# A change to a kernel

A Trainium2 kernel in raw Bass. Each change is traced through the code before it is run; then its result is given, and at the end why.

## The inputs

The reference program's inputs, by name, type and shape:

~~~text
L0_attn_x: float16 [4, 512, 512]
L0_attn_Wq: float16 [512, 512]
L0_attn_Wk: float16 [512, 128]
L0_attn_Wv: float16 [512, 128]
L0_attn_Wo: float16 [512, 512]
L0_ffn_SU_ug: float32 [512]
L0_ffn_SU_dp: float32 [2048]
L0_ffn_Wscale_ug: float32 [4096]
L0_ffn_Wscale_dp: float32 [512]
L0_ffn_W_up: float32 [2048, 512]
L0_ffn_W_gate: float32 [2048, 512]
L0_ffn_W_down: float32 [512, 2048]
L1_attn_Wq: float32 [384, 512]
L1_attn_Wk: float32 [384, 512]
L1_attn_Wv: float32 [384, 512]
L1_attn_Wo: float32 [512, 384]
L1_attn_Wb: float32 [6, 512]
L1_attn_Wa: float32 [6, 512]
L1_attn_Wg: float32 [384, 512]
L1_attn_conv_q: float32 [384, 4]
L1_attn_conv_k: float32 [384, 4]
L1_attn_conv_v: float32 [384, 4]
L1_attn_o_norm_w: float32 [64]
L1_attn_A_log: float32 [6]
L1_attn_dt_bias: float32 [6]
L1_ffn_up_weight: float32 [2048, 512]
L1_ffn_down_weight: float32 [512, 2048]
L1_ffn_up_scale: float32 [2048]
L1_ffn_down_scale: float32 [512]
L1_ffn_output_scale: float32 [1]
~~~

## The kernel

This version passes the check below. Parts that the changes do not touch are left out, as marked.

~~~python
import concourse.bass as bass
from concourse import mybir
from contextlib import ExitStack
F32 = mybir.dt.float32
F16 = mybir.dt.float16
I32 = mybir.dt.int32
ALU = mybir.AluOpType
ACT = mybir.ActivationFunctionType
AX = mybir.AxisListType
P = 128
B, T, D = 4, 512, 512
KT = D // P
TT = T // P
NT = B * TT
NH, NKV = 32, 8
G = NH // NKV
DH = D // NH
VW = 2 * DH
SC = G * TT
INTER = 2048
FT = INTER // P
UG = 2 * FT
NCH = UG // 4
RAISE = 16.0
NU = B * NKV
STEPS = SC // 2
BSTEPS = NKV * STEPS
LAG = 9
SLOTS = 4
OT = KT + 1
FFN_STEP = 32
DOWN_END = (8, 16, 24, 32)
# ... lines 33 to 43 stand in the diff
        b, m = t // BSTEPS, t % BSTEPS
        if t % STEPS == 0 and 0 < t <= NU * STEPS:
            order.append(("mT", t // STEPS - 1))
        if t % 16 == Q_STEP and t // 16 + 1 < NU // 2:
            order.append(("q", t // 16 + 1))
        if m == V_STEP and b + 1 < B:
            order.append(("v", b + 1))
        if m == K_STEP and b + 1 < B:
            order.append(("k", b + 1))
        if b and m in OUT_STEP:
            order.append(("wo", (b - 1) * TT + OUT_STEP.index(m)))
    return {k: n for n, k in enumerate(order)}
def layer0(nc, d, x1_dram):
    ctx = ExitStack()
    with ctx:
        def sb(name, shape, dt):
            return ctx.enter_context(nc.sbuf_tensor(name, shape, dt))
        def sem(name):
            return ctx.enter_context(nc.semaphore(name))
        bank = [ctx.enter_context(nc.psum_tensor(f"bank{i}", [P, 512], F32)) for i in range(8)]
        SA, SB, OB, GB, MISC = bank[0:2], bank[2:4], bank[4], bank[5:7], bank[7]
        ident = sb("ident", [P, P], F16)
# ... lines 66 to 71 stand in the diff
        wo = sb("wo", [P, KT, D], F16)
        ug_hi = sb("ug_hi", [P, KT, 2 * INTER], F16)
        ug_lo = sb("ug_lo", [P, KT, 2 * INTER], F16)
        dn = sb("dn", [P, FT, D], F32)
        su_raw = sb("su_raw", [P, KT], F32)
        sud = sb("sud", [P, FT], F32)
        sudn = sb("sudn", [P, FT], F32)
        wsc = sb("wsc", [P, UG], F32)
        wsd = sb("wsd", [P, D], F32)
        amax = sb("amax", [P, 1 + NCH], F32)
        amaxa = sb("amaxa", [P, 1 + NCH], F32)
        powr = sb("powr", [P, 1 + NCH], F32)
        invp = sb("invp", [P, 1 + NCH], F32)
        sun = sb("sun", [P, KT], F32)
        suc = sb("suc", [P, 2, KT], F32)
        usc = sb("usc", [P, UG], F32)
        gsc = sb("gsc", [P, FT], F32)
        hsc = sb("hsc", [P, FT], F32)
        xnT = sb("xnT", [P, KT, B * T], F16)
        st = sb("st", [P, NT, 6], F32)
        mv = sb("mv", [P, NT, 2], F32)
        sd = sb("sd", [P, NT], F32)
# ... lines 94 to 102 stand in the diff
        kst = sb("kst", [P, T], F16)
        qB = sb("qB", [P, 2, T], F16)
        mS = sb("mS", [P, 2, TT, P], F16)
        probs = sb("probs", [P, 2 * G, T], F16)
# ... lines 107 to 109 left out
        otok = sb("otok", [P, SC, 32], F16)
        oT = sb("oT", [P, OT, T], F16)
        tg = sb("tg", [P, T], F32)
        fd = sb("fd", [P, 2, D], F32)
# ... lines 114 to 157 stand in the diff
                sp.wait_ge(S["mb_took"], MB["k", b] + 1)
                if u < SLOTS:
                    sp.wait_ge(S["slots_set"], 2)
                else:
                    sp.wait_ge(S["sb_ps"], (u - SLOTS + 1) * SC)
                for j in range(G):
                    r = 64 * (u % 2) + DH * j
                    sp.dma_start(qs[32 * j:32 * j + DH, slot, :], qst[r:r + DH, u // 2 % 2, :]).then_inc(S[f"heads_in{slot}"], 16)
# ... lines 166 to 173 stand in the diff
                    tt = OUT_STEP.index(m)
                    n = b * TT + tt
                    if n >= 2:
# ... lines 177 to 181 left out
                    sp.wait_ge(S["x1_ready"], n + 1)
                    sp.dma_start(x1_dram[b, tt], x1[:, tt % 2, :]).then_inc(S[f"x1_out{tt % 2}"], 16)
            sp.wait_ge(S["x1_out0"], 16 * NT // 2)
# ... lines 185 to 213 stand in the diff
                v.tensor_scalar(amaxa[:, c:c + 1], amaxa[:, c:c + 1], 1e-30, None, ALU.max).then_inc(S["pow_a"], 1)
                v.wait_ge(S["pow_a"], 3 * c + 1)
                v.tensor_scalar(powr[:, c:c + 1].bitcast(I32), amaxa[:, c:c + 1].bitcast(I32), 0x7F800000, None,
                                ALU.bitwise_and).then_inc(S["pow_a"], 1)
                v.wait_ge(S["pow_a"], 3 * c + 2)
                v.reciprocal(invp[:, c:c + 1], powr[:, c:c + 1]).then_inc(S["pow_a"], 1)
                v.wait_ge(S["pow_a"], 3 * c + 3)
            v.tensor_reduce(amax[:, 0:1], su_raw[:, :], AX.X, ALU.max,
                            apply_absolute_value=True).then_inc(S["amax_ready"], 1)
            power_of_two(0)
# ... lines 224 to 286 stand in the diff
                qt, j = divmod(i, G)
                v.tensor_reduce(mS[:, u % 2, qt, 32 * j + DH:32 * j + DH + 1], SA[n % 2][:, :], AX.X,
                                ALU.max).then_inc(S["max_done"], 1)
            def q_aug(u):
                v.wait_ge(S["mb_full"], MB["mT", u] + 1)
                v.wait_ge(S[f"heads_in{u % SLOTS}"], 128 * (u // SLOTS + 1))
                if u >= 2:
                    v.wait_ge(S["sb_ps"], (u - 1) * SC)
                v.tensor_tensor(qB[:, u % 2, :], qs[:, u % SLOTS, :], MISC[:, :].bitcast(F16)[:, 0:T],
# ... lines 296 to 305 stand in the diff
                                       ALU.mult, ALU.mult).then_inc(S["gb_took"], 1)
            def to_tokens(u):
                v.wait_ge(S["pv_done"], (u + 1) * TT)
# ... lines 309 to 311 left out
            def divide(u):
                g = u % NKV
                v.wait_ge(S["o_free"], u + 1)
                v.reciprocal(rl[:, :].rearrange("p (c d) -> p c d", d=1), oblk[:, :, DH:DH + 1]).then_inc(S["rl_ready"], 1)
# ... lines 316 to 321 left out
            def to_features(u):
                pair = u // 2
                v.wait_ge(S["o_done"], u + 1)
                if pair >= OT:
# ... lines 326 to 333 stand in the diff
            def second_gate(n):
                v.wait_ge(S["th_ready"], n + 1)
                v.scalar_tensor_tensor(th[:, n % 2, :], th[:, n % 2, :], 1.0, fd[:, n % 2, :],
                                       ALU.add, ALU.mult).then_inc(S["g2_done"], 1)
            def gated(n):
                v.wait_ge(S["g2_done"], n + 1)
                v.wait_ge(S["mb_full"], MB["wo", n] + 1)
                v.scalar_tensor_tensor(fd[:, n % 2, :], MISC[:, :], 0.5, th[:, n % 2, :],
                                       ALU.mult, ALU.mult).then_inc(S["mb_took"], 1)
            def residual(n):
                v.wait_ge(S["mb_took"], MB["wo", n] + 1)
# ... lines 345 to 357 stand in the diff
                    up_mul((t - 2) // BSTEPS, ((t - 2) % BSTEPS - FFN_STEP) // 2)
                if t % STEPS == 0 and 0 < t <= NU * STEPS:
                    q_aug(t // STEPS - 1)
                if t % STEPS == 2 and 0 <= t // STEPS - 2 < NU:
# ... lines 362 to 370 left out
                if b and m - 1 in OUT_STEP:
                    gated((b - 1) * TT + OUT_STEP.index(m - 1))
                if b and m - 2 in OUT_STEP:
# ... lines 374 to 405 stand in the diff
                    for slot in range(SLOTS):
                        a.wait_ge(S[f"heads_in{slot}"], 128 * (b * NKV // SLOTS))
                a.activation(kst[:, :], MISC[:, :], ACT.Copy).then_inc(S["mb_took"], 1)
            def evict_q(i):
                a.wait_ge(S["mb_full"], MB["q", i] + 1)
# ... lines 411 to 413 left out
                a.activation(qst[:, i % 2, :], MISC[:, :], ACT.Copy).then_inc(S["mb_took"], 1)
            def evict_v(b):
                a.wait_ge(S["mb_full"], MB["v", b] + 1)
                if b >= 2:
                    a.wait_ge(S["pv_done"], (b - 1) * NKV * TT)
                a.activation(vaug[:, b % 2, :, :, 0:DH], MISC[:, :].rearrange("p (t g c) -> p t g c", t=TT, g=NKV),
                             ACT.Copy).then_inc(S["mb_took"], 1)
            def exps(n):
                a.wait_ge(S["sb_ps"], n + 1)
                if n >= 2 * G:
                    a.wait_ge(S["pv_done"], n // G - 1)
# ... lines 425 to 449 stand in the diff
                if t % 16 == Q_STEP + 1 and t // 16 + 1 < NU // 2:
                    evict_q(t // 16 + 1)
                if m == V_STEP + 1 and b + 1 < B:
                    evict_v(b + 1)
                if m == K_STEP + 1 and b + 1 < B:
                    evict_k(b + 1)
                if b and m - 1 in DOWN_END:
# ... lines 457 to 491 stand in the diff
                pe.wait_ge(S["mb_took"], MB["q", i])
                b, tile = divmod(i, KT)
                for kt in range(KT):
                    mm = pe.matmul(MISC[:, :], wq[:, kt, tile * P:(tile + 1) * P], xnb(b, kt), start=kt == 0, stop=kt == KT - 1)
                mm.then_inc(S["mb_full"], 1)
            def project_k(b):
                if b:
                    pe.wait_ge(S["mb_took"], MB["k", b])
# ... lines 500 to 502 left out
            def project_v(b):
                pe.wait_ge(S["mb_took"], MB["v", b])
                for tt in range(TT):
                    for kt in range(KT):
                        mm = pe.matmul(MISC[:, tt * P:(tt + 1) * P], xnT[:, kt, b * T + tt * P:b * T + (tt + 1) * P],
                                       wv[:, kt, :], start=kt == 0, stop=kt == KT - 1)
                mm.then_inc(S["mb_full"], 1)
            def project_o(n):
# ... lines 511 to 516 stand in the diff
                mm.then_inc(S["mb_full"], 1)
            def turn_maxima(u):
                pe.wait_ge(S["mb_took"], MB["mT", u])
                pe.wait_ge(S["max_done"], (u + 1) * SC)
                bk = MISC[:, :].bitcast(F16)
                for qt in range(TT):
                    mm = pe.transpose(bk[:, qt * P:(qt + 1) * P], mS[:, u % 2, qt, :], ident[:, :])
                mm.then_inc(S["mb_full"], 1)
            def score_a(n):
                u, i = divmod(n, SC)
                qt, j = divmod(i, G)
                pe.matmul(SA[n % 2][:, :], qs[32 * j:32 * j + 32, u % SLOTS, qt * P:(qt + 1) * P],
                          ks[32 * j:32 * j + 32, u % SLOTS, :], start=True, stop=True).then_inc(S["sa_ps"], 1)
# ... lines 530 to 534 left out
            def four_scores(t):
# ... lines 536 to 539 left out
                if second and (t - LAG) % STEPS == 0:
                    pe.wait_ge(S["mb_took"], MB["mT", (t - LAG) // STEPS] + 1)
# ... lines 542 to 551 left out
            def weigh(w):
# ... lines 553 to 557 left out
                if kt == 0 and g == 0:
                    pe.wait_ge(S["mb_took"], MB["v", b] + 1)
                for j in range(G):
                    mm = pe.matmul(OB[32 * j:32 * j + 32, :], vaug[:, b % 2, kt, g, :], probs[:, (G * w + j) % (2 * G), :],
# ... lines 562 to 571 stand in the diff
                mm = pe.matmul(GB[n % 2][:, :], w[:, kt, col:col + P], xnb(b, kt), start=r == 0, stop=r == 2 * KT - 1)
# ... lines 573 to 594 stand in the diff
                    if b < B and m >= FFN_STEP:
                        for r in range(KT * half, KT * half + KT):
                            ffn_mm(b, m - FFN_STEP, r)
                    if half == 0 and t % STEPS == 0 and 0 < t <= NU * STEPS:
                        turn_maxima(t // STEPS - 1)
                if t % 16 == Q_STEP and t // 16 + 1 < NU // 2:
                    project_q(t // 16 + 1)
                if m == V_STEP and b + 1 < B:
                    project_v(b + 1)
                if m == K_STEP and b + 1 < B:
                    project_k(b + 1)
# ... lines 606 to 617 left out
LEVELS = (4, 5, 6)
SYS = LH * NB
ORDER = (3, 4, 5, 0, 1, 2, 6, 7, 8)
# ... lines 621 to 625 left out
HT = 2048 // P
# ... lines 627 to 632 left out
        for tt in range(TT):
# ... lines 634 to 637 left out
        for tt in range(TT + 1):
# ... lines 639 to 655 left out
def layer1(nc, d, x1_dram, lt_dram, s_dram, t_dram, out_dram):
    VI, AI = bank_order()
    ctx = ExitStack()
    with ctx:
        def sb(name, shape, dt=F32):
            return ctx.enter_context(nc.sbuf_tensor(name, shape, dt))
        def sem(name):
            return ctx.enter_context(nc.semaphore(name))
# ... lines 664 to 668 left out
        ident, upto, after, ones = (cmat[:, i, :] for i in range(4))
# ... lines 670 to 676 left out
        up = sb("up", [P, KT, 2048], F16)
        down = sb("down", [P, HT, D], F16)
# ... lines 679 to 694 left out
        st = sb("l1_st", [P, TT, 6])
        mv = sb("l1_mv", [P, TT, 2])
        rs0 = sb("rs0", [P, TT])
        rs = sb("l1_rs", [P, TT])
# ... lines 699 to 716 left out
        def quadrants(i):
            half = big[:, i].rearrange("p h c -> p (h c)")
# ... lines 719 to 729 left out
        fd, th, sqf, ba = ca, ct, yT[:, 0, :], yT[0:2 * LH, 1, :]
# ... lines 731 to 757 left out
        S = {n: sem("l1_" + n) for n in sum(OWN.values(), []) + [
            "const", "w_in0", "w_in1", "wo_in", "up_in0", "up_in1", "dn_in0", "dn_in1",
            "turns", "m_h", "m_r", "m_a", "m_p", "un_r", "w1h_r", "w1l_r", "up_r", "down_r",
            "pads", "usn_r", "dsc_r", "negA_r", "onw_r"]}
# ... lines 762 to 772 left out
        def _(sp):
            def load_x(n):
                sp.dma_start(xb, x1_dram[n].rearrange("t p n -> p t n")).then_inc(S["xb_in"], 16)
            load_x(0)
            for i in range(2):
                sp.dma_start(wst[:, 2 * i:2 * i + 2], d["w1"][:, 2 * i:2 * i + 2]).then_inc(S[f"w_in{i}"], 16)
# ... lines 779 to 786 left out
            sp.dma_start(dnst[0], d["downw"][:, 0:HT // 2]).then_inc(S["dn_in0"], 16)
            sp.wait_ge(S["up_r"], 1)
            sp.dma_start(dnst[1], d["downw"][:, HT // 2:]).then_inc(S["dn_in1"], 16)
            sp.dma_start(wo1[:, :, :], d["wo1"]).then_inc(S["wo_in"], 16)
            for b in range(B):
# ... lines 792 to 810 left out
                for par in range(2):
                    sp.dma_start(ssol[par * SYS:(par + 1) * SYS],
                                 s_dram.rearrange("(s q h) (b i) -> q (h b) s i", s=2, q=2, i=BS)[par]).then_inc(S["s_in"], 16)
# ... lines 814 to 837 left out
            sp.wait_ge(S["out0"], 16 * B * TT // 2)
            sp.wait_ge(S["out1"], 16 * B * TT // 2)
        @block.gpsimd
        def _(pool):
# ... lines 842 to 844 left out
            def rsqrt_var(n):
                pool.wait_ge(S["rs0_r"], n + 1)
                pool.tensor_tensor(rs[:, :], rs0[:, :], expo[:, 0:TT], ALU.pow).then_inc(S["rs_r"], 1)
# ... lines 848 to 858 left out
            def hidden(b, ht):
# ... lines 860 to 863 left out
                pool.tensor_tensor(hid[:, 1, ht, :], r32s[ht % 2][:, :], hid[:, 0, ht, :], ALU.subtract).then_inc(S["hid_r"], 1)
# ... lines 865 to 926 left out
        def _(v):
# ... lines 928 to 981 left out
            for b in range(B):
# ... lines 983 to 987 left out
                def conv(m):
                    n = b * NM + m
                    v.wait_ge(S["a_took"], AI[b, "pre", m] + 1)
                    src, c, cm = pre[:, m % 2, :], cas[m % 3], ORDER[m]
# ... lines 992 to 1164 left out
                    v.scalar_tensor_tensor(fd[:, :], take("wo", tt)[:, :], 0.5, th[:, :], ALU.mult, ALU.mult).then_inc(S["v_took"], 1)
# ... lines 1166 to 1169 left out
        def _(a):
            def turn_x(n, kts):
                for kt in kts:
                    a.wait_ge(S["a_full"], AI[n, "xT", kt] + 1)
                    a.activation(xT[:, kt, :, :].rearrange("p a b -> p (a b)"), abank[AI[n, "xT", kt] % 3][:, :].bitcast(F16), ACT.Copy).then_inc(S["a_took"], 1)
# ... lines 1175 to 1298 left out
        def _(pe):
            pe.wait_ge(S["const"], 16 * 12)
            def turn_x(n, kts):
                for kt in kts:
                    past(pe, "a_took", AI[n, "xT", kt] - 2)
                    pe.wait_ge(S["xl_r"], (n + 1) * TT)
                    bk = abank[AI[n, "xT", kt] % 3][:, :].bitcast(F16)
                    for i, t in enumerate((xh, xl)):
                        for tt in range(TT):
                            mm = pe.transpose(bk[:, i * T + tt * P:i * T + (tt + 1) * P], t[:, tt, kt * P:(kt + 1) * P], ident16[:, :])
                    mm.then_inc(S["a_full"], 1)
            turn_x(0, range(KT))
            for b in range(B):
# ... lines 1312 to 1395 left out
                for tt in range(TT):
# ... lines 1397 to 1410 left out
                    if tt == 1:
                        bk = afill("sT")
                        pe.wait_ge(S["small_r"], b * 5 + 3)
                        pe.transpose(bk[0:TT * LH, 0:P], sn.rearrange("p t h -> p (t h)"), ident).then_inc(S["a_full"], 1)
# ... lines 1415 to 1427 left out
                for tt in range(TT + 1):
# ... lines 1429 to 1433 left out
                    def product_X(lv):
# ... lines 1435 to 1437 left out
                        else:
                            pe.wait_ge(S["v_took"], VI[b, "Y", tt, lv - 1] + 1)
# ... lines 1440 to 1449 left out
                    def products_Y(lv):
                        fill, full, E, qs = ((vfill, "v_full", E4, 2), (afill, "a_full", E5, 1))[lv - LEVELS[0]]
# ... lines 1452 to 1454 left out
                        else:
                            pe.wait_ge(S["v_took"], VI[b, "YT", tt, lv - 1] + 1)
                        pe.wait_ge(S["v_took"], VI[b, "X", tt, lv] + 1)
# ... lines 1458 to 1532 left out
                for tt in range(TT):
# ... lines 1534 to 1544 left out
                    if tt == 0:
                        turn_y(TT - 1)
                        pe.wait_ge(S["wo_in"], 16)
# ... lines 1548 to 1554 left out
def host_layout(i):
# ... lines 1556 to 1567 left out
    wo = a["L0_attn_Wo"].reshape(KT, 2, G, DH, D).transpose(0, 2, 1, 3, 4)
    o["wo"] = c(rows(wo.reshape(D, D)))
    ug = np.concatenate([a["L0_ffn_W_up"], a["L0_ffn_W_gate"]], 0).T
# ... lines 1571 to 1593 left out
    o["blocks"] = c((r[:, None] % HD // BS == np.arange(HD)[None, :] // BS).astype(np.float32))
    o["hsel"] = c((np.arange(P)[:, None] // HD == np.arange(2)[None, :]).astype(np.float32))
    o["ident16"] = np.eye(P, dtype=np.float16)
    had = np.array([[1.0]], np.float32)
# ... lines 1598 to 1603 stand in the diff
    return o
def kernel(**inputs):
    import numpy as np
# ... lines 1607 to 1621 left out
~~~

## The check

Each version is built for the chip and then run in the instruction-level simulator with its race detector on. The run must end, and the outputs must be finite and agree with the reference within bounds. A version can fail by a data race, a semaphore race, a deadlock, NaN or inf, wrong values, a read of memory that it has not written, or a refusal by the build. The simulator fills memory that was never written with NaN and refuses most reads of bytes that still belong to an earlier tile. The race detector takes semaphore waits and drains, with what follows from them, as order. Queue order serves between TensorE's matmuls and transposes, except in the row-tile case below; on another engine it does not order a compute instruction's write after an earlier compute instruction's read, whatever the distance. It also counts as data races, when nothing orders them, two engines on one PSUM bank and 32-partition quadrant, reads included; two matmuls from different row tiles of one tiling mode into one bank and quadrant; and two Pool instructions in which different Q7 cores both read or both write the same 16 partitions, the cores being counted from each operand's start partition. A wait on an engine's compute instruction covers its earlier compute instructions. Most reads of SBUF or PSUM bytes last written under another tensor's name are refused, padding included.

## Change 1, to the kernel above

~~~diff
--- before.py
+++ after.py
@@ -33,11 +33,37 @@
 OUT_STEP = (17, 19, 28, 35)
 Q_STEP, V_STEP, K_STEP = 5, 43, 49
 TEND = B * BSTEPS + OUT_STEP[-1] + 4
-def gb_gate(b, ft):
-    return b * (2 * FT + TT) + 2 * ft
-def gb_down(n):
-    b, tt = divmod(n, TT)
-    return gb_gate(b, FT) + tt
+CHUNKS = (0, 4, 1, 5, 2, 6, 3, 7)
+PREP = 1
+DN_STEP = 28
+def gb_order():
+    order = [("xnT", n) for n in range(B * KT)]
+    for t in range(TEND):
+        b, m = t // BSTEPS, t % BSTEPS
+        if 0 <= t - PREP - 2 < NCH * KT:
+            order.append(("ug", t - PREP - 2))
+        if 0 <= t - DN_STEP < FT // 2:
+            order += [("dn", 2 * (t - DN_STEP)), ("dn", 2 * (t - DN_STEP) + 1)]
+        if b and m < FFN_STEP and m % 8 == 0:
+            order.append(("down", (b - 1) * TT + m // 8))
+        if b < B and m >= FFN_STEP:
+            order.append(("gu", b, m - FFN_STEP))
+    return {k: n for n, k in enumerate(order)}
+def dn_slots():
+    where, spare, steps = list(range(FT)), FT, []
+    for half in (0, 1):
+        for lv in range(3):
+            for a in range(8 * half, 8 * half + 8):
+                if not a >> lv & 1:
+                    steps.append((where[a], where[a + (1 << lv)], spare))
+                    where[a + (1 << lv)], spare = spare, where[a + (1 << lv)]
+    for a in range(8):
+        steps.append((where[a], where[a + 8], spare))
+        where[a + 8], spare = spare, where[a + 8]
+    home = [spare if w == FT else w for w in where]
+    return steps, where, home
+DN_STEPS, DN_FROM, DN_HOME = dn_slots()
+DN_TURN = [ft for a in range(8) for ft in (a, a + 8)]
 def misc_order():
     order = [("k", 0), ("q", 0), ("v", 0)]
     for t in range(TEND):
@@ -66,6 +92,7 @@
         onecol = sb("onecol", [P, 1], F32)
         epscol = sb("epscol", [P, 1], F32)
         had = sb("had", [P, P], F32)
+        nhad = sb("nhad", [P, P], F32)
         wq = sb("wq", [P, KT, NH * DH], F16)
         wk = sb("wk", [P, KT, NKV * DH], F16)
         wv = sb("wv", [P, KT, NKV * DH], F16)
@@ -94,9 +121,8 @@
         rs = sb("rs", [P, NT], F32)
         h = sb("h", [P, FT, T], F32)
         hflat = h[:, :, :].rearrange("p a b -> p (a b)")
-        wbuf = [hflat[:, i * 2048:(i + 1) * 2048].rearrange("p (k n) -> p k n", k=KT) for i in range(2)]
-        bfly = hflat[:, 4096:6144].rearrange("p (k n) -> p k n", k=KT)
-        bout = hflat[:, 6144:8192].rearrange("p (k n) -> p k n", k=KT)
+        bfly = [hflat[:, i * 2048:(i + 1) * 2048].rearrange("p (k n) -> p k n", k=KT) for i in range(2)]
+        wbuf = [hflat[:, i * 2048:(i + 1) * 2048].rearrange("p (k n) -> p k n", k=KT) for i in range(2, 4)]
         qs = sb("qs", [P, SLOTS, T], F16)
         ks = sb("ks", [P, SLOTS, T], F16)
         qst = sb("qst", [P, 2, T], F16)
@@ -114,44 +140,46 @@
         th = sb("th", [P, 2, D], F32)
         xres = sb("xres", [P, 2, D], F16)
         x1 = th
-        dflat = dn[:, :, :].rearrange("p a b -> p (a b)").bitcast(F16).rearrange("p (i t n) -> p i t n", i=2, t=NT)
-        x16, xn = dflat[:, 0], dflat[:, 1]
+        def x16(b):
+            return ug_lo[:, :, CHUNKS[2 * b] * 512:(CHUNKS[2 * b] + 1) * 512]
+        def xn(b):
+            return ug_lo[:, :, CHUNKS[2 * b + 1] * 512:(CHUNKS[2 * b + 1] + 1) * 512]
+        def dn_slot(i):
+            return dn[:, i, :] if i < FT else fd[:, 0, :]
         S = {n: sem(n) for n in (
-            "x_in0", "x_in1", "x_in2", "x_in3", "const_in", "w_in0", "w_in1", "dn_in", "proj_in", "scal_in",
-            "stats", "mvr", "sd_ready", "rs_ready", "xn_ready", "xnT_ps", "xnT_ready",
-            "amax_ready", "amax_all", "pow_a", "pow_b", "suc_ready", "bf1", "bf2", "ug_ps", "ug_hi_ready", "ug_lo_ready",
-            "sc_ready", "dbf", "dn_ps", "dn_ready", "init", "slots_set", "heads_in0", "heads_in1", "heads_in2", "heads_in3",
+            "x_in0", "x_in1", "x_in2", "x_in3", "const_in", "w_in0", "w_in1", "dn_in0", "dn_in1", "proj_in", "wo_in", "had_in", "scal_in",
+            "stats", "mvr", "sd_ready", "rs_ready", "xn_ready",
+            "amax_ready", "amax_all", "pow_a", "pow_b", "suc_ready", "bf1", "ug_hi_ready", "sc_ready", "dbf", "dn_ready",
+            "init", "slots_set", "heads_in0", "heads_in1", "heads_in2", "heads_in3",
             "sa_ps", "max_done", "sb_ps", "p_ready", "pv_done", "o_free", "rl_ready", "o_done", "oT_ready",
             "mb_full", "mb_took", "gb_full", "gb_took", "tanh_ready", "th_ready", "g2_done",
             "x1_ready", "x1_out0", "x1_out1", "xres_in0", "xres_in1")}
-        MB = misc_order()
+        MB, GO = misc_order(), gb_order()
         block = ctx.enter_context(nc.Block())
         @block.sync
         def _(sp):
-            for b in range(B):
-                sp.dma_start(x16[:, b * TT:(b + 1) * TT, :],
-                             d["x"][b].rearrange("(t p) n -> p t n", p=P)).then_inc(S[f"x_in{b}"], 16)
+            def load_x(b):
+                sp.dma_start(x16(b), d["x"][b].rearrange("(t p) n -> p t n", p=P)).then_inc(S[f"x_in{b}"], 16)
+            def load_chunk(p):
+                if p >= 2:
+                    sp.wait_ge(S["bf1"], (p - 1) * 2)
+                    sp.wait_ge(S["amax_ready"], p)
+                sp.dma_start(wbuf[p % 2], d["ug"][CHUNKS[p]]).then_inc(S[f"w_in{p % 2}"], 16)
+            load_x(0)
             sp.dma_start(ident[:, :], d["ident16"]).then_inc(S["const_in"], 16)
-            sp.dma_start(had[:, :], d["had"]).then_inc(S["const_in"], 16)
             sp.dma_start(onecol[:, :], d["onecol"]).then_inc(S["const_in"], 16)
+            sp.dma_start(wk[:, :, :], d["wk"]).then_inc(S["proj_in"], 16)
+            sp.dma_start(wq[:, :, :], d["wq"]).then_inc(S["proj_in"], 16)
+            sp.dma_start(wv[:, :, :], d["wv"]).then_inc(S["proj_in"], 16)
+            for b in range(1, B):
+                load_x(b)
+            sp.dma_start(had[:, :], d["had"]).then_inc(S["had_in"], 16)
+            sp.dma_start(nhad[:, :], d["nhad"]).then_inc(S["had_in"], 16)
             sp.dma_start(su_raw[:, :], d["su_ug"]).then_inc(S["scal_in"], 16)
             sp.dma_start(sud[:, :], d["su_dp"]).then_inc(S["scal_in"], 16)
             sp.dma_start(wsc[:, :], d["wscale_ug"]).then_inc(S["scal_in"], 16)
             sp.dma_start(wsd[:, :], d["wscale_dp"].partition_broadcast(P)).then_inc(S["scal_in"], 16)
-            def load_down():
-                sp.wait_ge(S["xnT_ps"], NT)
-                sp.dma_start(dn[:, :, :], d["down"]).then_inc(S["dn_in"], 16)
-            for c in range(NCH):
-                if c == 4:
-                    load_down()
-                if c >= 2:
-                    sp.wait_ge(S["bf1"], (c - 1) * 2)
-                    sp.wait_ge(S["amax_ready"], c)
-                sp.dma_start(wbuf[c % 2], d["ug"][c]).then_inc(S[f"w_in{c % 2}"], 16)
-            sp.dma_start(wq[:, :, :], d["wq"]).then_inc(S["proj_in"], 16)
-            sp.dma_start(wk[:, :, :], d["wk"]).then_inc(S["proj_in"], 16)
-            sp.dma_start(wv[:, :, :], d["wv"]).then_inc(S["proj_in"], 16)
-            sp.dma_start(wo[:, :, :], d["wo"]).then_inc(S["proj_in"], 16)
+            load_chunk(0)
             def load_heads(u):
                 b, g, slot = u // NKV, u % NKV, u % SLOTS
                 sp.wait_ge(S["mb_took"], MB["q", u // 2] + 1)
@@ -166,8 +194,15 @@
                     sp.dma_start(ks[32 * j:32 * j + DH, slot, :], kst[DH * g:DH * g + DH, :]).then_inc(S[f"heads_in{slot}"], 16)
             load_heads(0)
             load_heads(1)
+            load_chunk(1)
             for t in range(TEND):
                 b, m = t // BSTEPS - 1, t % BSTEPS
+                if t in (1, 3):
+                    sp.dma_start(dn[:, 4 * (t - 1):4 * (t - 1) + 8, :], d["down"][:, 4 * (t - 1):4 * (t - 1) + 8, :]).then_inc(S[f"dn_in{t // 2}"], 16)
+                if t == 5:
+                    sp.dma_start(wo[:, :, :], d["wo"]).then_inc(S["wo_in"], 16)
+                if (t - PREP - 2) % 4 == 0 and 2 <= (t - PREP - 2) // 4 + 2 < NCH:
+                    load_chunk((t - PREP - 2) // 4 + 2)
                 if t % STEPS == STEPS - 2 and 1 < t // STEPS + 2 < NU:
                     load_heads(t // STEPS + 2)
                 if b >= 0 and m in OUT_STEP:
@@ -185,29 +220,54 @@
             sp.wait_ge(S["x1_out1"], 16 * NT // 2)
         @block.gpsimd
         def _(pool):
+            pool.memset(epscol[:, :], 1e-5).then_inc(S["init"], 1)
+            pool.memset(qs[:, :, :], 0.0).then_inc(S["slots_set"], 1)
             pool.memset(mS[:, :, :, :], 0.0).then_inc(S["init"], 1)
             pool.memset(vaug[:, :, :, :, :], 1.0).then_inc(S["init"], 1)
-            pool.memset(epscol[:, :], 1e-5).then_inc(S["init"], 1)
-            pool.memset(qs[:, :, :], 0.0).then_inc(S["slots_set"], 1)
-            for c in range(1 + NCH):
+            def all_reduce(c):
                 pool.wait_ge(S["amax_ready"], c + 1)
                 pool.partition_all_reduce(amaxa[:, c:c + 1], amax[:, c:c + 1], P,
                                           bass.bass_isa.ReduceOp.max).then_inc(S["amax_all"], 1)
+            def dn_pair(k):
+                if k in (0, 12):
+                    pool.wait_ge(S[f"dn_in{k // 12}"], 16)
+                a, b, spare = DN_STEPS[k]
+                if k:
+                    pool.wait_ge(S["dbf"], 2 * k)
+                pool.tensor_tensor(dn_slot(spare), dn_slot(a), dn_slot(b), ALU.subtract).then_inc(S["dbf"], 1)
+                pool.tensor_tensor(dn_slot(a), dn_slot(a), dn_slot(b), ALU.add).then_inc(S["dbf"], 1)
+            all_reduce(0)
+            all_reduce(1)
+            for p in range(1, NCH):
+                all_reduce(1 + p)
+                for k in range(5 * (p - 1), min(5 * p, len(DN_STEPS))):
+                    dn_pair(k)
         @block.vector
         def _(v):
-            for tt in range(NT):
-                if tt % TT == 0:
-                    v.wait_ge(S[f"x_in{tt // TT}"], 16)
-                v.bn_stats(st[:, tt, :], x16[:, tt, :]).then_inc(S["stats"], 1)
-            for tt in range(NT):
-                v.wait_ge(S["stats"], tt + 1)
-                v.bn_aggr(mv[:, tt, :], st[:, tt, :]).then_inc(S["mvr"], 1)
-            v.wait_ge(S["sd_ready"], 1)
-            v.reciprocal(rs[:, :], sd[:, :]).then_inc(S["rs_ready"], 1)
-            v.wait_ge(S["rs_ready"], 1)
-            for tt in range(NT):
-                v.tensor_scalar(xn[:, tt, :], x16[:, tt, :], mv[:, tt, 0:1], rs[:, tt:tt + 1],
-                                ALU.subtract, ALU.mult).then_inc(S["xn_ready"], 1)
+            def statistics(b):
+                v.wait_ge(S[f"x_in{b}"], 16)
+                for tt in range(TT):
+                    v.bn_stats(st[:, b * TT + tt, :], x16(b)[:, tt, :]).then_inc(S["stats"], 1)
+                for tt in range(b * TT, (b + 1) * TT):
+                    v.wait_ge(S["stats"], tt + 1)
+                    v.bn_aggr(mv[:, tt, :], st[:, tt, :]).then_inc(S["mvr"], 1)
+            def normalise(b):
+                bs = slice(b * TT, (b + 1) * TT)
+                v.wait_ge(S["sd_ready"], b + 1)
+                v.reciprocal(rs[:, bs], sd[:, bs]).then_inc(S["rs_ready"], 1)
+                v.wait_ge(S["rs_ready"], b + 1)
+                for tt in range(TT):
+                    n = b * TT + tt
+                    v.tensor_scalar(xn(b)[:, tt, :], x16(b)[:, tt, :], mv[:, n, 0:1], rs[:, n:n + 1],
+                                    ALU.subtract, ALU.mult).then_inc(S["xn_ready"], 1)
+            statistics(0)
+            statistics(1)
+            normalise(0)
+            statistics(2)
+            normalise(1)
+            statistics(3)
+            normalise(2)
+            normalise(3)
             v.wait_ge(S["scal_in"], 16 * 4)
             def power_of_two(c):
                 v.wait_ge(S["amax_all"], c + 1)
@@ -224,63 +284,41 @@
             v.tensor_scalar(sun[:, :], su_raw[:, :], invp[:, 0:1], RAISE, ALU.mult, ALU.mult).then_inc(S["pow_b"], 1)
             v.tensor_scalar(sudn[:, :], sud[:, :], float(INTER) ** -0.5, None, ALU.mult).then_inc(S["sc_ready"], 1)
             v.wait_ge(S["pow_b"], 1)
-            def low_halves(c):
-                for kt in range(KT):
-                    n = KT * c + kt
-                    v.wait_ge(S["ug_hi_ready"], n + 1)
-                    v.scalar_tensor_tensor(ug_lo[:, kt, c * 512:(c + 1) * 512], bank[n % 4][:, :],
-                                           suc[:, c % 2, kt:kt + 1], ug_hi[:, kt, c * 512:(c + 1) * 512],
-                                           ALU.mult, ALU.subtract).then_inc(S["ug_lo_ready"], 1)
-            for c in range(NCH):
-                par = c % 2
-                w = wbuf[par]
-                v.wait_ge(S[f"w_in{par}"], 16 * (c // 2 + 1))
-                v.tensor_reduce(amax[:, 1 + c:2 + c], w, AX.XY, ALU.max,
+            def chunk_max(p):
+                v.wait_ge(S[f"w_in{p % 2}"], 16 * (p // 2 + 1))
+                v.tensor_reduce(amax[:, 1 + p:2 + p], wbuf[p % 2], AX.XY, ALU.max,
                                 apply_absolute_value=True).then_inc(S["amax_ready"], 1)
-                if c:
-                    v.wait_ge(S["bf2"], 2 * c)
-                wp = w.rearrange("p (a s) n -> p a s n", s=2)
-                tp = bfly.rearrange("p (a s) n -> p a s n", s=2)
+            def chunk_pairs(p):
+                if p >= 2:
+                    v.wait_ge(S["gb_full"], GO["ug", KT * (p - 2) + KT - 1] + 1)
+                wp = wbuf[p % 2].rearrange("p (a s) n -> p a s n", s=2)
+                tp = bfly[p % 2].rearrange("p (a s) n -> p a s n", s=2)
                 v.tensor_tensor(tp[:, :, 0, :], wp[:, :, 0, :], wp[:, :, 1, :], ALU.add).then_inc(S["bf1"], 1)
                 v.tensor_tensor(tp[:, :, 1, :], wp[:, :, 0, :], wp[:, :, 1, :], ALU.subtract).then_inc(S["bf1"], 1)
-                if c:
-                    low_halves(c - 1)
-                    v.wait_ge(S["ug_ps"], KT * c)
-                v.wait_ge(S["bf1"], 2 * (c + 1))
-                v.tensor_tensor(bout[:, 0:2, :], bfly[:, 0:2, :], bfly[:, 2:4, :], ALU.add).then_inc(S["bf2"], 1)
-                v.tensor_tensor(bout[:, 2:4, :], bfly[:, 0:2, :], bfly[:, 2:4, :], ALU.subtract).then_inc(S["bf2"], 1)
-                power_of_two(c + 1)
-                if c > 1:
-                    v.wait_ge(S["ug_hi_ready"], KT * (c - 1))
-                    v.wait_ge(S["ug_lo_ready"], KT * (c - 1))
-                v.tensor_scalar(suc[:, par, :], sun[:, :], invp[:, c + 1:c + 2], None, ALU.mult).then_inc(S["suc_ready"], 1)
-                v.tensor_scalar(usc[:, 4 * c:4 * c + 4], wsc[:, 4 * c:4 * c + 4], powr[:, c + 1:c + 2],
+            def chunk_scales(p):
+                c, par = CHUNKS[p], p % 2
+                power_of_two(p + 1)
+                if p > 1:
+                    v.wait_ge(S["gb_took"], GO["ug", KT * (p - 2) + KT - 1] + 1)
+                v.tensor_scalar(suc[:, par, :], sun[:, :], invp[:, p + 1:p + 2], None, ALU.mult).then_inc(S["suc_ready"], 1)
+                v.tensor_scalar(usc[:, 4 * c:4 * c + 4], wsc[:, 4 * c:4 * c + 4], powr[:, p + 1:p + 2],
                                 float(D) ** -0.5 / RAISE, ALU.mult, ALU.mult).then_inc(S["sc_ready"], 1)
-                v.wait_ge(S["sc_ready"], 2 * c + 2)
-                v.wait_ge(S["suc_ready"], c + 1)
+                v.wait_ge(S["sc_ready"], 2 * p + 2)
+                v.wait_ge(S["suc_ready"], p + 1)
                 v.tensor_scalar(usc[:, 4 * c:4 * c + 4], usc[:, 4 * c:4 * c + 4], powr[:, 0:1],
                                 None, ALU.mult).then_inc(S["sc_ready"], 1)
-            low_halves(NCH - 1)
-            v.wait_ge(S["sc_ready"], 2 * NCH + 1)
-            v.tensor_scalar(gsc[:, :], usc[:, FT:UG], 0.5, None, ALU.mult).then_inc(S["sc_ready"], 1)
-            v.scalar_tensor_tensor(hsc[:, :], usc[:, 0:FT], 0.5, usc[:, FT:UG], ALU.mult, ALU.mult).then_inc(S["sc_ready"], 1)
-            v.wait_ge(S["dn_in"], 16)
-            v.wait_ge(S["xnT_ps"], NT)
-            v.wait_ge(S["ug_ps"], KT * NCH)
-            src, dst = dn, h
-            for lv in range(3):
-                a = src[:, :, :].rearrange("p (a s c) n -> p a s (c n)", s=2, c=1 << lv)
-                o = dst[:, :, :].rearrange("p (a s c) n -> p a s (c n)", s=2, c=1 << lv)
-                if lv:
-                    v.wait_ge(S["dbf"], 2 * lv)
-                v.tensor_tensor(o[:, :, 0, :], a[:, :, 0, :], a[:, :, 1, :], ALU.add).then_inc(S["dbf"], 1)
-                v.tensor_tensor(o[:, :, 1, :], a[:, :, 0, :], a[:, :, 1, :], ALU.subtract).then_inc(S["dbf"], 1)
-                src, dst = dst, src
-            v.wait_ge(S["dbf"], 6)
-            for i in range(0, FT // 2, 2):
-                lo, hi = slice(i, i + 2), slice(i + FT // 2, i + FT // 2 + 2)
-                v.tensor_tensor(dn[:, lo, :], h[:, lo, :], h[:, hi, :], ALU.add).then_inc(S["dbf"], 1)
-                v.tensor_tensor(dn[:, hi, :], h[:, lo, :], h[:, hi, :], ALU.subtract).then_inc(S["dbf"], 1)
+            def low_half(n):
+                p, kt = divmod(n, KT)
+                c, k = CHUNKS[p], GO["ug", n]
+                v.wait_ge(S["ug_hi_ready"], n + 1)
+                v.wait_ge(S["gb_took"], k)
+                v.scalar_tensor_tensor(ug_lo[:, kt, c * 512:(c + 1) * 512], GB[k % 2][:, :],
+                                       suc[:, p % 2, kt:kt + 1], ug_hi[:, kt, c * 512:(c + 1) * 512],
+                                       ALU.mult, ALU.subtract).then_inc(S["gb_took"], 1)
+            def gate_scales():
+                v.wait_ge(S["sc_ready"], 2 * NCH + 1)
+                v.tensor_scalar(gsc[:, :], usc[:, FT:UG], 0.5, None, ALU.mult).then_inc(S["sc_ready"], 1)
+                v.scalar_tensor_tensor(hsc[:, :], usc[:, 0:FT], 0.5, usc[:, FT:UG], ALU.mult, ALU.mult).then_inc(S["sc_ready"], 1)
             def row_max(n):
                 v.wait_ge(S["sa_ps"], n + 1)
                 u, i = divmod(n, SC)
@@ -296,10 +334,13 @@
                                 ALU.subtract).then_inc(S["mb_took"], 1)
             def gate_mul(b, ft):
                 v.wait_ge(S["tanh_ready"], b * FT + ft + 1)
-                n = gb_gate(b, ft)
+                n = GO["gu", b, 2 * ft]
+                v.wait_ge(S["gb_took"], n)
                 v.scalar_tensor_tensor(tg[:, :], tg[:, :], 1.0, GB[n % 2][:, :], ALU.add, ALU.mult).then_inc(S["gb_took"], 1)
             def up_mul(b, ft):
-                n = gb_gate(b, ft) + 1
+                n = GO["gu", b, 2 * ft + 1]
+                if b == 0 and ft == 0:
+                    v.wait_ge(S["sc_ready"], 2 * NCH + 3)
                 v.wait_ge(S["gb_took"], n)
                 v.wait_ge(S["gb_full"], n + 1)
                 v.scalar_tensor_tensor(h[:, ft, :], GB[n % 2][:, :], hsc[:, ft:ft + 1], tg[:, :],
@@ -326,8 +367,9 @@
                     v.wait_ge(S["mb_full"], MB["wo", ((pair - OT) // KT) * TT + TT - 1] + 1)
                 v.transpose(oT[:, pair % OT, :], otok[:, :, :].rearrange("p c d -> p (c d)")).then_inc(S["oT_ready"], 1)
             def scale_down(n):
-                k = gb_down(n)
+                k = GO["down", n]
                 v.wait_ge(S["gb_full"], k + 1)
+                v.wait_ge(S["gb_took"], k)
                 if n >= 2:
                     v.wait_ge(S["x1_ready"], n - 1)
                 v.tensor_tensor(fd[:, n % 2, :], GB[k % 2][:, :], wsd[:, :], ALU.mult).then_inc(S["gb_took"], 1)
@@ -345,13 +387,22 @@
                 v.wait_ge(S[f"xres_in{n % 2}"], 16 * (n // 2 + 1))
                 v.tensor_tensor(x1[:, n % 2, :], fd[:, n % 2, :], xres[:, n % 2, :], ALU.add).then_inc(S["x1_ready"], 1)
             v.wait_ge(S["init"], 3)
-            v.wait_ge(S["dn_ready"], FT)
-            v.wait_ge(S["sc_ready"], 2 * NCH + 3)
             for t in range(TEND):
                 b, m = t // BSTEPS, t % BSTEPS
                 if t < NU * STEPS:
                     row_max(2 * t)
                     row_max(2 * t + 1)
+                p, r = divmod(t - PREP, 4)
+                if r == 2 and 0 <= p < NCH:
+                    chunk_scales(p)
+                    if p == NCH - 1:
+                        gate_scales()
+                if 0 <= t - PREP - 3 < NCH * KT:
+                    low_half(t - PREP - 3)
+                if r == 0 and 0 <= p < NCH:
+                    chunk_max(p)
+                if r == 1 and 0 <= p < NCH:
+                    chunk_pairs(p)
                 if b < B and m > FFN_STEP and m % 2:
                     gate_mul(b, (m - FFN_STEP) // 2)
                 if t > FFN_STEP + 1 and (t - 2) // BSTEPS < B and (t - 2) % BSTEPS >= FFN_STEP and t % 2 == 0:
@@ -374,32 +425,34 @@
                     residual((b - 1) * TT + OUT_STEP.index(m - 2))
         @block.scalar
         def _(a):
-            a.wait_ge(S["init"], 3)
-            a.wait_ge(S["mvr"], NT)
-            a.activation(sd[:, :], mv[:, :, 1], ACT.Sqrt, bias=epscol[:, :]).then_inc(S["sd_ready"], 1)
-            for b in range(B):
+            a.wait_ge(S["const_in"], 32)
+            a.wait_ge(S["slots_set"], 1)
+            a.activation(ks[:, :, :], qs[:, :, :], ACT.Identity, bias=onecol[:, :]).then_inc(S["slots_set"], 1)
+            a.wait_ge(S["init"], 1)
+            def deviations(b):
+                bs = slice(b * TT, (b + 1) * TT)
+                a.wait_ge(S["mvr"], (b + 1) * TT)
+                a.activation(sd[:, bs], mv[:, bs, 1], ACT.Sqrt, bias=epscol[:, :]).then_inc(S["sd_ready"], 1)
+            def evict_x(b):
                 for kt in range(KT):
                     n = b * KT + kt
-                    a.wait_ge(S["xnT_ps"], n + 1)
-                    a.activation(xnT[:, kt, b * T:(b + 1) * T], bank[4 + n % 4][:, :].bitcast(F16)[:, 0:T],
-                                 ACT.Copy).then_inc(S["xnT_ready"], 1)
-            for c in range(NCH):
-                a.wait_ge(S["suc_ready"], c + 1)
-                for kt in range(KT):
-                    n = KT * c + kt
-                    a.wait_ge(S["ug_ps"], n + 1)
-                    a.activation(ug_hi[:, kt, c * 512:(c + 1) * 512], bank[n % 4][:, :], ACT.Copy,
-                                 scale=suc[:, c % 2, kt:kt + 1]).then_inc(S["ug_hi_ready"], 1)
-            a.wait_ge(S["sc_ready"], 1)
-            for n in range(FT):
-                q, r = divmod(n, 4)
-                ft = 2 * q + r % 2 + (FT // 2) * (r // 2)
-                a.wait_ge(S["dn_ps"], n + 1)
-                a.activation(dn[:, ft, :], bank[4 + n % 4][:, :], ACT.Copy,
-                             scale=sudn[:, ft:ft + 1]).then_inc(S["dn_ready"], 1)
-            a.wait_ge(S["const_in"], 48)
-            a.wait_ge(S["sc_ready"], 2 * NCH + 3)
-            a.activation(ks[:, :, :], qs[:, :, :], ACT.Identity, bias=onecol[:, :]).then_inc(S["slots_set"], 1)
+                    a.wait_ge(S["gb_full"], n + 1)
+                    a.activation(xnT[:, kt, b * T:(b + 1) * T], GB[n % 2][:, :].bitcast(F16)[:, 0:T],
+                                 ACT.Copy).then_inc(S["gb_took"], 1)
+            def high_half(n):
+                p, kt = divmod(n, KT)
+                c, k = CHUNKS[p], GO["ug", n]
+                a.wait_ge(S["suc_ready"], p + 1)
+                a.wait_ge(S["gb_full"], k + 1)
+                a.activation(ug_hi[:, kt, c * 512:(c + 1) * 512], GB[k % 2][:, :], ACT.Copy,
+                             scale=suc[:, p % 2, kt:kt + 1]).then_inc(S["ug_hi_ready"], 1)
+            def evict_dn(n):
+                ft, k = DN_TURN[n], GO["dn", n]
+                a.wait_ge(S["sc_ready"], 1)
+                a.wait_ge(S["gb_full"], k + 1)
+                a.wait_ge(S["gb_took"], k)
+                a.activation(dn[:, DN_HOME[ft], :], GB[k % 2][:, :], ACT.Copy,
+                             scale=sudn[:, ft:ft + 1]).then_inc(S["gb_took"], 1)
             def evict_k(b):
                 a.wait_ge(S["mb_full"], MB["k", b] + 1)
                 if b:
@@ -425,25 +478,40 @@
                 a.activation(probs[:, n % (2 * G), :], SB[n % 2][:, :], ACT.Exp,
                              scale=float(DH) ** -0.5).then_inc(S["p_ready"], 1)
             def tanh_gate(b, ft):
-                n = gb_gate(b, ft)
+                n = GO["gu", b, 2 * ft]
+                if b == 0 and ft == 0:
+                    a.wait_ge(S["sc_ready"], 2 * NCH + 3)
                 a.wait_ge(S["gb_full"], n + 1)
                 if ft:
-                    a.wait_ge(S["gb_took"], n)
+                    a.wait_ge(S["gb_took"], GO["gu", b, 2 * ft - 1] + 1)
                 elif b:
-                    a.wait_ge(S["gb_took"], gb_gate(b - 1, FT))
+                    a.wait_ge(S["gb_took"], GO["gu", b - 1, 2 * FT - 1] + 1)
                 a.activation(tg[:, :], GB[n % 2][:, :], ACT.Tanh, scale=gsc[:, ft:ft + 1]).then_inc(S["tanh_ready"], 1)
             def tanh_down(n):
-                a.wait_ge(S["gb_took"], gb_down(n) + 1)
+                a.wait_ge(S["gb_took"], GO["down", n] + 1)
                 if n >= 2:
                     a.wait_ge(S[f"x1_out{n % 2}"], 16 * (n // 2))
                 a.activation(th[:, n % 2, :], fd[:, n % 2, :], ACT.Tanh, scale=0.5).then_inc(S["th_ready"], 1)
+            deviations(0)
+            deviations(1)
+            evict_x(0)
+            deviations(2)
             evict_k(0)
             evict_q(0)
+            deviations(3)
+            a.wait_ge(S["init"], 3)
             evict_v(0)
+            for b in range(1, B):
+                evict_x(b)
             for t in range(TEND):
                 b, m = t // BSTEPS, t % BSTEPS
                 if b < B and m > FFN_STEP and m % 2:
                     tanh_gate(b, (m - FFN_STEP) // 2)
+                if 0 <= t - PREP - 2 < NCH * KT:
+                    high_half(t - PREP - 2)
+                if 0 <= t - DN_STEP < FT // 2:
+                    evict_dn(2 * (t - DN_STEP))
+                    evict_dn(2 * (t - DN_STEP) + 1)
                 if 0 <= t - LAG < NU * STEPS:
                     exps(2 * (t - LAG))
                     exps(2 * (t - LAG) + 1)
@@ -457,35 +525,32 @@
                     tanh_down((b - 1) * TT + DOWN_END.index(m - 1))
         @block.tensor
         def _(pe):
-            pe.wait_ge(S["const_in"], 48)
-            for b in range(B):
+            pe.wait_ge(S["const_in"], 32)
+            def turn_x(b):
                 pe.wait_ge(S["xn_ready"], (b + 1) * TT)
                 for kt in range(KT):
                     n = b * KT + kt
-                    if n >= 4:
-                        pe.wait_ge(S["xnT_ready"], n - 3)
-                    bk = bank[4 + n % 4][:, :].bitcast(F16)
+                    if n >= 2:
+                        pe.wait_ge(S["gb_took"], n - 1)
+                    bk = GB[n % 2][:, :].bitcast(F16)
                     for tt in range(TT):
-                        mm = pe.transpose(bk[:, tt * P:(tt + 1) * P], xn[:, b * TT + tt, kt * P:(kt + 1) * P], ident[:, :])
-                    mm.then_inc(S["xnT_ps"], 1)
-            for c in range(NCH):
-                pe.wait_ge(S["bf2"], 2 * (c + 1))
-                for kt in range(KT):
-                    n = KT * c + kt
-                    if n >= 4:
-                        pe.wait_ge(S["ug_lo_ready"], n - 3)
-                    pe.matmul(bank[n % 4][:, :], had[:, :], bout[:, kt, :], start=True, stop=True).then_inc(S["ug_ps"], 1)
-            pe.wait_ge(S["xnT_ready"], NT)
-            for n in range(FT):
-                q, r = divmod(n, 4)
-                ft = 2 * q + r % 2 + (FT // 2) * (r // 2)
-                pe.wait_ge(S["dbf"], 6 + 2 * q + 1 + r // 2)
-                if n >= 4:
-                    pe.wait_ge(S["dn_ready"], n - 3)
-                pe.matmul(bank[4 + n % 4][:, :], had[:, :], dn[:, ft, :], start=True, stop=True).then_inc(S["dn_ps"], 1)
-            pe.wait_ge(S["proj_in"], 64)
-            pe.wait_ge(S["dn_ready"], FT)
-            pe.wait_ge(S["ug_lo_ready"], KT * NCH)
+                        mm = pe.transpose(bk[:, tt * P:(tt + 1) * P], xn(b)[:, tt, kt * P:(kt + 1) * P], ident[:, :])
+                    mm.then_inc(S["gb_full"], 1)
+            def transform_ug(n):
+                p, o = divmod(n, KT)
+                k = GO["ug", n]
+                if n == 0:
+                    pe.wait_ge(S["had_in"], 32)
+                pe.wait_ge(S["gb_took"], k - 1)
+                pe.wait_ge(S["bf1"], 2 * (p + 1))
+                pe.matmul(GB[k % 2][:, :], had[:, :], bfly[p % 2][:, o % 2, :], start=True, stop=False)
+                pe.matmul(GB[k % 2][:, :], (had, nhad)[o // 2][:, :], bfly[p % 2][:, 2 + o % 2, :],
+                          start=False, stop=True).then_inc(S["gb_full"], 1)
+            def transform_dn(n):
+                ft, k = DN_TURN[n], GO["dn", n]
+                pe.wait_ge(S["gb_took"], k - 1)
+                pe.wait_ge(S["dbf"], 2 * (len(DN_STEPS) - 7 + n // 2))
+                pe.matmul(GB[k % 2][:, :], had[:, :], dn_slot(DN_FROM[ft]), start=True, stop=True).then_inc(S["gb_full"], 1)
             def xnb(b, kt):
                 return xnT[:, kt, b * T:(b + 1) * T]
             def project_q(i):
@@ -511,6 +576,8 @@
                 b, tt = divmod(n, TT)
                 pe.wait_ge(S["mb_took"], MB["wo", n])
                 pe.wait_ge(S["oT_ready"], (b + 1) * KT)
+                if n == 0:
+                    pe.wait_ge(S["wo_in"], 16)
                 for kt in range(KT):
                     mm = pe.matmul(MISC[:, :], oT[:, (b * KT + kt) % OT, tt * P:(tt + 1) * P], wo[:, kt, :],
                                    start=kt == 0, stop=kt == KT - 1)
@@ -562,10 +629,12 @@
                                    start=kt == 0, stop=kt == TT - 1)
                 mm.then_inc(S["pv_done"], 1)
             def ffn_mm(b, c, r):
-                n = gb_gate(b, 0) + c
+                n = GO["gu", b, c]
                 ft, up = divmod(c, 2)
-                if r == 0 and n >= 2:
+                if r == 0:
                     pe.wait_ge(S["gb_took"], n - 1)
+                    if b == 0 and ft % 4 == 0:
+                        pe.wait_ge(S["gb_took"], GO["ug", 4 * (2 * (ft // 4) + 1 - up) + KT - 1] + 1)
                 kt, part = divmod(r, 2)
                 w = (ug_hi, ug_lo)[part]
                 col = ft * P + (0 if up else INTER)
@@ -573,22 +642,32 @@
                 if r == 2 * KT - 1:
                     mm.then_inc(S["gb_full"], 1)
             def down_mm(n, ft):
-                k = gb_down(n)
+                k = GO["down", n]
                 if ft == 0:
                     pe.wait_ge(S["gb_took"], k - 1)
-                    pe.wait_ge(S["gb_took"], gb_gate(n // TT, FT))
-                mm = pe.matmul(GB[k % 2][:, :], h[:, ft, n % TT * P:(n % TT + 1) * P], dn[:, ft, :], start=ft == 0, stop=ft == FT - 1)
+                    pe.wait_ge(S["gb_took"], GO["gu", n // TT, 2 * FT - 1] + 1)
+                mm = pe.matmul(GB[k % 2][:, :], h[:, ft, n % TT * P:(n % TT + 1) * P], dn[:, DN_HOME[ft], :], start=ft == 0, stop=ft == FT - 1)
                 if ft == FT - 1:
                     mm.then_inc(S["gb_full"], 1)
+            turn_x(0)
+            pe.wait_ge(S["proj_in"], 48)
+            pe.wait_ge(S["gb_took"], KT)
             project_k(0)
             project_q(0)
             project_v(0)
+            for b in range(1, B):
+                turn_x(b)
             for t in range(TEND):
                 b, m = t // BSTEPS, t % BSTEPS
                 if t < NU * STEPS + LAG:
                     four_scores(t)
                 if t % 2 and t > LAG and (t - LAG - 2) // 2 < NU * TT:
                     weigh((t - LAG - 2) // 2)
+                if 0 <= t - PREP - 2 < NCH * KT:
+                    transform_ug(t - PREP - 2)
+                if 0 <= t - DN_STEP < FT // 2:
+                    transform_dn(2 * (t - DN_STEP))
+                    transform_dn(2 * (t - DN_STEP) + 1)
                 for half in range(2):
                     if b and m < FFN_STEP:
                         down_mm((b - 1) * TT + m // 8, 2 * (m % 8) + half)
@@ -1598,6 +1677,7 @@
     while had.shape[0] < P:
         had = np.block([[had, had], [had, -had]])
     o["had"] = c(had.astype(np.float32))
+    o["nhad"] = c(-had.astype(np.float32))
     one = np.zeros((P, 1), np.float32)
     one[DH::32] = 1.0
     o["onecol"] = one
~~~

### Trace

1. Hunks in order.
 - `gb_order` replaces `gb_gate`/`gb_down`: one order for GB banks 5 and 6 (`xnT`, `ug`, `dn`, `down`, `gu`). `dn_slots` gives a 17-slot butterfly schedule.
 - `nhad` is added (512 B per partition). `bfly` becomes two buffers at h rows 0-7; `wbuf` moves to h rows 8-15.
 - `x16(b)` and `xn(b)` move into `ug_lo` chunks. `dn_slot(16)` is `fd[:, 0, :]`. Semaphores are renamed.
 - SP interleaves chunk, down and wo loads with the heads.
 - Pool reorders its memsets and runs the down butterflies (`dn_pair`, `dbf`).
 - VectorE splits statistics per batch and does chunk work inside the t loop; `low_half` increments `gb_took`.
 - ScalarE: `deviations`, `evict_x`, `high_half`, `evict_dn`.
 - TensorE: `turn_x`, `transform_ug` (two matmuls into a bank), `transform_dn`, and changed ffn/down waits.
 - The host adds `nhad`.

2. Constants: TT=4, SC=16, STEPS=8, NU=32, BSTEPS=64, FT=16, NCH=8. `order` begins with 16 `xnT` entries, so `GO["ug", n]` is 16+n for n up to 25. At t=28 the order adds ug 25 (41), dn 0 (42), dn 1 (43).

3. Is x data overwritten too early in `ug_lo`? x16(0) is chunk 0 and xn(0) is chunk 4. `low_half(0)` waits `gb_took` 16. That count needs `evict_x` of all batches, hence `turn_x`, hence `xn_ready` 16, after every VectorE read of x16. The chain closes it. The tensor name is still `ug_lo`.

4. `load_chunk(p)` waits `bf1` 2(p-1) and `amax_ready` p. For p=2 these are the two butterflies of chunk 0 and its maximum (su is count 1, chunk 0 is count 2). For p=7 they are 12 and 7, the work of chunk 5. The `wbuf` reuse is covered.

5. `bfly[p % 2]` is rewritten from p=2 after `gb_full` reaches `GO["ug", 4(p-2)+3]+1`, the last TensorE read of chunk p-2. The matmul pair computes had·b[o%2] ± had·b[2+o%2], which equals the old second butterfly followed by the transform. The first has start=True, the second start=False, stop=True, so the second accumulates where the bits are set. Nothing else enters that bank between them. This closes.

6. Several engines now increment `gb_took`. Can their order differ from GO? `low_half`, `evict_dn`, `gate_mul`, `up_mul` and `scale_down` each wait for exactly their own index before incrementing; `evict_x` is ScalarE alone for 0-15. No semaphore race appears here.

7. `init` is raised by Pool alone, with epscol now first, so `wait_ge(S["init"], 1)` before Sqrt names epscol. `slots_set` goes 1 by Pool, then 2 by ScalarE after its wait. Both hold.

8. Pool's `dn_pair`. There are 2·12 steps plus 8, so 32. Pair 0 is a=slot 0, b=slot 1, spare=16:
 `pool.tensor_tensor(dn_slot(spare), dn_slot(a), dn_slot(b), ALU.subtract).then_inc(S["dbf"], 1)`
 `pool.tensor_tensor(dn_slot(a), dn_slot(a), dn_slot(b), ALU.add).then_inc(S["dbf"], 1)`
 The first reads slot 0. The second writes slot 0. What stands between them? The only wait on `dbf`, `pool.wait_ge(S["dbf"], 2 * k)`, is before the pair, and is skipped at k=0. Nothing waits for the subtract's increment (`dbf` 2k+1). No other engine sits between either. The check does not take queue order on Pool as order for a write after an earlier read. The GPSIMD reference in the Trainium skill says a Pool instruction's completion gates what waits on its semaphore and does not hold back the next Pool instruction. Same-core processing would probably keep the numbers right on the chip, but the detector's stated rule leaves this read and write unordered. The same occurs in a middle pair (k=12, waits 24, slot 8 read then written) and at k=31.

9. Does another operand make the pair safe? The spare slot differs from a and b in each step, so only slot a is affected, and it is always affected. VectorE's old butterflies wrote to a different tensor than they read, and waited `dbf` per level. The in-place write is new.

10. Later reads of dn: `transform_dn(n)` waits `dbf` 2(25+n//2): 50 for n=0 and 64 for n=15. Pair 24 makes features 0 and 8, matching `DN_TURN`. Loads 0-7 and 8-15 are waited at k=0 and k=12. Slot 16 in `fd` is read by TensorE before `scale_down(0)`, which waits `gb_full`.

11. Progress at t=28. TensorE issues transform_ug(25), transform_dn(0), transform_dn(1). The last waits `gb_took` 43-1=42, so entry 41 (ug 25) must be taken. That is `low_half(25)`, which VectorE reaches in iteration t=29 (`low_half(t - PREP - 3)`), after `row_max(58)`. `row_max(58)` waits `sa_ps` 59. The body of `four_scores` is left out; the printed prologue issues no scores ahead of the loop, so score 58 appears to belong to TensorE's t=29. If so, TensorE waits for VectorE and VectorE for TensorE: a hang. ScalarE's `evict_dn(0)` waits `gb_took` 42 and cannot help.

12. When is each met? Pair 0 follows `all_reduce(2)`, which needs `chunk_max(1)` at t - PREP = 4, that is t=5, and `dn_in0` issued at t=1. The cycle of step 11 forms at t=28, much later, and rests on an omitted body.

13. The remaining places close: `chunk_scales(p)` waits `gb_took` for chunk p-2 before rewriting `suc`; `sc_ready` totals 1+16+2=19, matching `2 * NCH + 3`; h rows 0-7 are rewritten by `up_mul` from t=34, after `gb_full` covers the last `bfly` reads ahead of it.

14. Weighing: the unordered in-place write in `dn_pair` is present on every schedule and is reached around t=5. The apparent hang at t=28 ranks second because it is later and depends on an omitted body. The forecast is a data race on dn slot 0 between the two Pool instructions of the first pair.

Verdict before the run: it fails with a data race (chance of passing: 4 in 100).

### Result

The version deadlocked.

~~~text
DeadlockException: Deadlock detected!
simulate(): machine quiescent with 15 timeline(s) still parked — deadlock:
  Core 0: DVE waits for PE, PE waits for ACT, ACT waits for DVE.
  Core 0: DVE is stuck at I-1061 (TensorReduce, kernel.py:326): sa_ps (Sem134) is 58 and must be >= 59. PE I-5484 (Matmult, kernel.py:595) would add 1, but comes 3 instructions after I-5480, where PE is stuck; 453 more instructions would add to it.
  Core 0: PE is stuck at I-5480 (EventSemaphore, just before kernel.py:553): gb_took (Sem146) is 41 and must be >= 42. ACT I-3213 (Activation, kernel.
~~~

## Trying a fix

Step 11 found it: PE I-5480 waits for `gb_took` 42 (stands at 41) in `transform_dn(1)`; DVE I-1061 is `row_max(58)`; the ACT part is cut. Placing dn before ug cures it. Also mended: step 8's pair, and slot 9, feature 1's home, still read by `DN_STEPS[31]`.

~~~diff
--- before.py
+++ after.py
@@ -41,8 +41,8 @@
     for t in range(TEND):
         b, m = t // BSTEPS, t % BSTEPS
+        if 0 <= t - DN_STEP < FT // 2:
+            order += [("dn", 2 * (t - DN_STEP)), ("dn", 2 * (t - DN_STEP) + 1)]
         if 0 <= t - PREP - 2 < NCH * KT:
             order.append(("ug", t - PREP - 2))
-        if 0 <= t - DN_STEP < FT // 2:
-            order += [("dn", 2 * (t - DN_STEP)), ("dn", 2 * (t - DN_STEP) + 1)]
         if b and m < FFN_STEP and m % 8 == 0:
             order.append(("down", (b - 1) * TT + m // 8))
@@ -236,4 +236,5 @@
                     pool.wait_ge(S["dbf"], 2 * k)
                 pool.tensor_tensor(dn_slot(spare), dn_slot(a), dn_slot(b), ALU.subtract).then_inc(S["dbf"], 1)
+                pool.wait_ge(S["dbf"], 2 * k + 1)
                 pool.tensor_tensor(dn_slot(a), dn_slot(a), dn_slot(b), ALU.add).then_inc(S["dbf"], 1)
             all_reduce(0)
@@ -450,4 +451,6 @@
                 ft, k = DN_TURN[n], GO["dn", n]
                 a.wait_ge(S["sc_ready"], 1)
+                if DN_HOME[ft] != DN_FROM[ft]:
+                    a.wait_ge(S["dbf"], 2 * len(DN_STEPS))
                 a.wait_ge(S["gb_full"], k + 1)
                 a.wait_ge(S["gb_took"], k)
@@ -508,9 +511,9 @@
                 if b < B and m > FFN_STEP and m % 2:
                     tanh_gate(b, (m - FFN_STEP) // 2)
-                if 0 <= t - PREP - 2 < NCH * KT:
-                    high_half(t - PREP - 2)
                 if 0 <= t - DN_STEP < FT // 2:
                     evict_dn(2 * (t - DN_STEP))
                     evict_dn(2 * (t - DN_STEP) + 1)
+                if 0 <= t - PREP - 2 < NCH * KT:
+                    high_half(t - PREP - 2)
                 if 0 <= t - LAG < NU * STEPS:
                     exps(2 * (t - LAG))
@@ -664,9 +667,9 @@
                 if t % 2 and t > LAG and (t - LAG - 2) // 2 < NU * TT:
                     weigh((t - LAG - 2) // 2)
-                if 0 <= t - PREP - 2 < NCH * KT:
-                    transform_ug(t - PREP - 2)
                 if 0 <= t - DN_STEP < FT // 2:
                     transform_dn(2 * (t - DN_STEP))
                     transform_dn(2 * (t - DN_STEP) + 1)
+                if 0 <= t - PREP - 2 < NCH * KT:
+                    transform_ug(t - PREP - 2)
                 for half in range(2):
                     if b and m < FFN_STEP:
~~~

At t=28 `transform_dn(1)` now needs only ug 24, taken in VectorE's own step 28; ug 25 then needs dn 0, which ScalarE evicts before `high_half(25)`. Steps 32 to 35 close likewise. The wait inside `dn_pair` orders its write. At t=29 `evict_dn(2)` waits for `dbf` 64, which needs `chunk_max(7)` in VectorE's step 29, reachable without that eviction. The remaining risk is a cycle through left-out lines, or another hidden race. Chance of passing: 83 in 100.

The patched version passed the check.

The pass confirms that dn before ug ends the hang, which cures it; it also clears `transform_dn(9)`, `low_half(29)` and `q_aug(3)` at t=32. Nothing was run on a chip. Neither added wait was tested alone: the one in `dn_pair` gives the order that the check's stated rule asks for. The `dbf` wait holds ScalarE until pair 31 is done.

## Why change 1 failed

In-order streams must not wait in a circle: a counted increment may not stand behind work that needs something the waiting engine issues only after its wait. That comes from the code and the message. Before the change the weight transforms ran ahead of the loop, on counters of their own, with no score between. A chip would hang as well; the Trainium skill's hang guide names unsatisfiable semaphore waits as a cause.

The trace in hindsight. Step 11 had the reported cycle with the right numbers, but step 14 ranked it below the supposed race of step 8, as later and dependent on an omitted body. The printed message is a deadlock and names no race, so the forecast of step 14 and the verdict missed the result. For the chip, the GPSIMD page has each core finish its own share before it starts the next instruction. Both instructions of a pair cover the same partitions, so each core should keep its order.

Step 10 checked only the reads of dn and passed over the write `a.activation(dn[:, DN_HOME[ft], :], ...)`. Running `dn_slots` by hand puts feature 1 in slot 16 with home 9, and pair 31 still reads slot 9. `evict_dn(2)` followed only `dbf` 52, while pair 31 gives 63 and 64. The opening of step 13, that the remaining places close, is therefore false.

Step 11 also stopped at the first cycle. At t=32 `transform_dn(9)` would have waited for `low_half(29)` of t=33, behind `q_aug(3)`, which needs the `turn_maxima(3)` that TensorE issues after its transforms. The patched version has neither cycle and orders the write to slot 9; no run showed the second cycle or the slot fault by itself.

To carry over. When banks shared by several engines are taken through one ordered counter inside a step loop, check for each wait that the increment it needs does not sit behind work needing anything that the waiting engine issues after that wait, in the same step or a later one. When results are written to relocated slots, also check each destination against the pending reads of that slot.
